# A change to a kernel

A Trainium2 kernel in raw Bass. Each change is traced through the code before it is run; then its result is given, and at the end why.

## The inputs

From the reference program:

~~~python
kernel_name = 'mk_xattn_seq_d1_seqx_r8_9db978'
~~~

The reference program's inputs, by name, type and shape:

~~~text
x: float32 [8, 56, 256]
ctx_2048: float32 [8, 1500, 256]
L0_xattn_ln1_scale: float32 [256]
L0_xattn_ln1_offset: float32 [256]
L0_xattn_wq1: float32 [256, 2048]
L0_xattn_bq1: float32 [2048]
L0_xattn_wk1: float32 [256, 2048]
L0_xattn_bk1: float32 [2048]
L0_xattn_wv1: float32 [256, 2048]
L0_xattn_bv1: float32 [2048]
L0_xattn_wo1: float32 [2048, 256]
L0_xattn_bo1: float32 [256]
L0_xattn_bias_k1: float32 [1, 1, 16, 128]
L0_xattn_bias_v1: float32 [1, 1, 16, 128]
L0_xattn_ln2_scale: float32 [256]
L0_xattn_ln2_offset: float32 [256]
L0_xattn_wq2: float32 [256, 2048]
L0_xattn_bq2: float32 [2048]
L0_xattn_wk2: float32 [256, 2048]
L0_xattn_bk2: float32 [2048]
L0_xattn_wv2: float32 [256, 2048]
L0_xattn_bv2: float32 [2048]
L0_xattn_wo2: float32 [2048, 256]
L0_xattn_bo2: float32 [256]
L0_xattn_bias_k2: float32 [1, 1, 16, 128]
L0_xattn_bias_v2: float32 [1, 1, 16, 128]
L0_xattn_ln_mlp_scale: float32 [256]
L0_xattn_ln_mlp_offset: float32 [256]
L0_xattn_w_fc1: float32 [256, 1024]
L0_xattn_b_fc1: float32 [1024]
L0_xattn_w_fc2: float32 [1024, 256]
L0_xattn_b_fc2: float32 [256]
~~~

## The kernel

This version passes the check below. Parts that the changes do not touch are left out, as marked.

~~~python
import concourse.bass as bass
from concourse import mybir
from contextlib import ExitStack
F32 = mybir.dt.float32
F32R = mybir.dt.float32r
ALU = mybir.AluOpType
ACT = mybir.ActivationFunctionType
X = mybir.AxisListType.X
ds = bass.ds
LAYERS, B, Q, D, H, K, T, F = 2, 8, 56, 256, 16, 128, 1500, 1024
P = 128
DC = D // P
ROWS = B * Q
RG = 4
RGP = ROWS // RG
FLAT = Q * H
TILES = FLAT // P
TQ = P // H
NT = B * TILES
CT = 125
XT = CT + 1
NCT = T // CT
PIECES = 4
PCT = NCT // PIECES
PT_COLS = T // PIECES
KEPT = (B - 1) * PIECES
BANK = 512
HALVES = 2
GT = (4, 3)
GROUPS = B * HALVES
STEPS = HALVES * NCT
LAYER_STEPS = B * STEPS
SUB_LAG, PV_LAG = 14, 17
RING = 4
NAT_STEPS = (9, 13, 17, 21)
TR_STEPS = (18, 22, 26, 30)
SPLIT_NEXT, SPLIT_SECOND = (12, 15), (0, 4)
QUARTER, QUARTERS = 32, 4
MOVES = QUARTERS * QUARTERS
TURNED = GROUPS - 1
TURN_STEP = 7
NAT_W = 2 * D + 2
FT = F // P
QUADS = H // 4
JOBS = 2 * H
SCALE = float(K) ** -0.5
LN_EPS = 1e-5
HI, LO = 0, 1
TERMS = ((HI, HI), (HI, LO), (LO, HI))
COL_LN = 0
COL_BQ = COL_LN + 3 * 2 * DC
COL_BV = COL_BQ + LAYERS * H
COL_B1 = COL_BV + LAYERS * H
N_COLS = COL_B1 + FT
INIT = 4
LN_CHAIN = 4
EXTRA = 80
LAST_HEAD = (H - 1) * TQ
def build(nc, x_rows, ctx_nat, ctx_tr, weights, cols, out_bias, head_rows, value_rows,
          ident_in, mask_in, pick_in, dk_rows, lb_flat, out):
    stack = ExitStack()
    with stack:
        place_at = [(nc.sbuf_base + 63) // 64 * 64]
        def sb(name, shape, dtype):
            size = 4
            for n in shape[1:]:
                size *= n
            at = place_at[0]
            place_at[0] += (size + 31) // 32 * 32
            return nc.alloc_sbuf_tensor_at(name, shape, dtype, offset=at)
        def sem(name):
            return stack.enter_context(nc.semaphore(name))
# ... lines 73 to 76 left out
        xres = sb("xres", [RGP, RG, D], F32)
        ident = sb("ident", [P, P], F32)
# ... lines 79 to 103 left out
        N_TR, N_NAT = DC * 2 * T, NCT * NAT_W
# ... lines 105 to 128 left out
        cs = [sb(f"cs{u}", [P, 2, ROWS], F32R) for u in range(4)]
# ... lines 130 to 142 left out
        ht32 = sb("ht32", [P, DC, ROWS], F32)
# ... lines 144 to 152 left out
        psum = stack.enter_context(nc.psum_tensor("psum", [P, 8 * BANK], F32))
        bank = [psum[:, i * BANK:(i + 1) * BANK] for i in range(8)]
        S_BANK = [bank[0], bank[1]]
        O_BANK = [bank[2 + j] for j in range(GT[0])]
        O_LAST = [bank[j] for j in range(GT[1])]
        NB_BANK, MT_BANK, OT_BANK = bank[6], bank[7], bank[7]
        OT_LAST = bank[1]
        PICK_BANK, LB_BANK, IDLE_BANK = bank[2], bank[4], bank[1]
        LN_BANK = [bank[7], bank[2]]
        Q_BANK = [bank[0], bank[1], bank[3], bank[4]]
        QP_BANK = [[bank[5], bank[6]], [bank[7], bank[2]]]
        C_BANK = [bank[0], bank[1], bank[7], bank[2]]
        Y_BANK = [bank[3], bank[4], bank[6], bank[5]]
        zeroed, filled = sem("zeroed"), sem("filled")
        x_in = [sem(f"x_in{g}") for g in range(RG)]
        tables_in, consts_in, bo_in = sem("tables_in"), sem("consts_in"), sem("bo_in")
        setup_step = sem("setup_step")
        cq_step, cq_ready, dv_ready = sem("cq_step"), sem("cq_ready"), sem("dv_ready")
        nat_in, tr_in = sem("nat_in"), sem("tr_in")
        nat_hi, nat_lo, tr_hi, tr_lo = sem("nat_hi"), sem("nat_lo"), sem("tr_hi"), sem("tr_lo")
        w_in = [sem(f"w_in{u}") for u in range(4)]
        w_hi, w_lo, w_used = sem("w_hi"), sem("w_lo"), sem("w_used")
# ... lines 175 to 178 left out
        ln_stats, ln_aggr, ln_chain, ln_pow = sem("ln_stats"), sem("ln_aggr"), sem("ln_chain"), sem("ln_pow")
        xn_ready, xt_mm = sem("xn_ready"), sem("xt_mm")
        h32_ready, h_hi, h_lo = sem("h32_ready"), sem("h_hi"), sem("h_lo")
        q_mm, q_hi, q_lo = sem("q_mm"), sem("q_hi"), sem("q_lo")
        qp_mm, qp_out = sem("qp_mm"), sem("qp_out")
        lb_mm, lb_rows_ready, lb_written = sem("lb_mm"), sem("lb_rows_ready"), sem("lb_written")
# ... lines 185 to 187 left out
        first_qs_hi, first_qs_lo = sem("first_qs_hi"), sem("first_qs_lo")
        most_qs_hi = sem("most_qs_hi")
        s_mm, copied, max_done = sem("s_mm"), sem("copied"), sem("max_done")
        mt_mm, max_ready, nb_mm = sem("mt_mm"), sem("max_ready"), sem("nb_mm")
        sub_done, exp_done, pt_lo, pv_mm = sem("sub_done"), sem("exp_done"), sem("pt_lo"), sem("pv_mm")
        rden_ready, pn_ready = sem("rden_ready"), sem("pn_ready")
        on_act, on_dve = sem("on_act"), sem("on_dve")
        ot_mm, ot_out, ot_last = sem("ot_mm"), sem("ot_out"), sem("ot_last")
        turned, moved = sem("turned"), sem("moved")
        pn_picked = sem("pn_picked")
        dv80_step, p80_hi, p80_lo = sem("dv80_step"), sem("p80_hi"), sem("p80_lo")
        pm_ready, oth_early, oth_hi, oth_lo = sem("pm_ready"), sem("oth_early"), sem("oth_hi"), sem("oth_lo")
        c_mm, c_hi, c_lo, g32_ready = sem("c_mm"), sem("c_hi"), sem("c_lo"), sem("g32_ready")
        y_mm, xb_ready, saved, x_ready = sem("y_mm"), sem("xb_ready"), sem("saved"), sem("x_ready")
        out_written = sem("out_written")
        settled = sem("settled")
        N_TABLES, N_CONSTS = 2, 2
        def settle(eng):
            eng.sem_inc(settled, 1)
        started_by = {
            "pe": [w_used, xt_mm, q_mm, qp_mm, lb_mm, s_mm, mt_mm, nb_mm, pv_mm, ot_mm, pn_picked, c_mm, y_mm],
            "act": [saved, w_hi, h_hi, q_hi, qp_out, most_qs_hi, first_qs_hi, copied, exp_done, on_act, ot_out,
                    p80_hi, oth_early, oth_hi, c_hi, g32_ready],
            "dve": [filled, x_ready, ln_stats, ln_aggr, ln_chain, xn_ready, h32_ready, h_lo, dk_ready, cq_step, cq_ready,
                    dv_ready, gp_ready, gp_used, q_lo, first_qs_lo, lb_rows_ready, nat_hi, tr_hi, max_done,
                    max_ready, sub_done, rden_ready, pn_ready, on_dve, ot_last, turned, moved, p80_lo,
                    oth_lo, c_lo, xb_ready],
            "pool": [zeroed, setup_step, nat_lo, tr_lo, w_lo, ln_pow, qs_hi, qs_lo, pt_lo, dv80_step, pm_ready],
        }
        def start(eng, name):
            for counter in started_by[name]:
                eng.sem_inc(counter, INIT)
        qt_tiles = qt[:].rearrange("p n c r -> p c n r")
        def head_rows_of(h):
            return qt[:].rearrange("p n c (h e) -> p c n h e", h=H, e=TQ)[:, :, :, ds(h, 1)].rearrange(
                "p c n a e -> p c n (a e)")
        def of_tiles(ap):
            return ap.rearrange("p (n r) -> p n r", r=P)
        def by_tile(ap):
            return ap.rearrange("p c (n e) -> p c n e", e=TQ)
        def ctx_tr_chunk(half, part, c):
            at = (half * 2 + part) * T + c * CT
            return ctx[:, at:at + CT]
        def keys_of(c):
            return XT if c == 0 else CT
        def ctx_nat_hi(c):
            at = N_TR + c * NAT_W
            return ctx[0:keys_of(c), at:at + D + 2]
        def ctx_nat_lo(c):
            at = N_TR + c * NAT_W + D + 2
            return ctx[0:keys_of(c), at:at + D]
        def as_f32(ap):
            return ap.bitcast(F32)
        def piece_views(p):
            nat = ctx[0:CT, ds(p * (PCT * NAT_W) + N_TR, PCT * NAT_W)].rearrange("p (t d) -> p t d", t=PCT)
            tr = ctx[:, 0:N_TR].rearrange("p (c h t) -> p c h t", c=DC, h=2)[:, :, :, ds(p * PT_COLS, PT_COLS)]
            return nat[:, :, 0:D], nat[:, :, D + 2:NAT_W], tr[:, :, HI], tr[:, :, LO]
        def slot(h, c):
            return slots[h][0:CT, c, :]
        def logits(h, c):
            return slots[h][0:keys_of(c), c, :]
        def split_weights(h, part, c):
            return pt[0:keys_of(c), part, c % RING, 0:GT[h] * P]
        def scores(h, k):
            return S_BANK[k % 2][0:CT, 0:GT[h] * P]
        def shift(h, c):
            return NB_BANK[0:keys_of(c), 0:GT[h] * P]
        def most_heads(ap):
            return ap.rearrange("p (n r) -> p n r", r=P)[:, :, 0:LAST_HEAD]
        def last_head(ap):
            return ap.rearrange("p c (n r) -> p c n r", r=P)[:, :, :, LAST_HEAD:P]
        def lagging(k, lag):
            i = k - lag
            h, c = divmod(i % STEPS, NCT)
            return i, h, c
        def batch_at(l, b):
            return b if l == 0 else b * -1 + (B - 1)
        def tiles_of(batch, h):
            return ds(batch * TILES + h * GT[0], GT[h])
        block = stack.enter_context(nc.Block())
        @block.sync
        def _(sp):
            def load_weight(job, u, products):
                sp.wait_ge(w_lo, INIT + job - 3)
                settle(sp)
                if products is not None:
                    sp.wait_ge(gp_ready, INIT + products)
                    settle(sp)
                sp.dma_start(w_raw[u][:], weights[ds(job, 1)].rearrange("a p n -> (a p) n")).then_inc(w_in[u], 16)
            def load_bias(m):
                sp.wait_ge(xb_ready, INIT + m * RG)
                sp.dma_start(bo[:], out_bias[m:m + 1, :].rearrange("a n -> (a n)").partition_broadcast(RGP)).then_inc(
                    bo_in, 16)
            def load_dk_first(m):
                sp.wait_ge(gp_used, INIT + m * H)
                sp.dma_start(dk_first[:], dk_rows[m:m + 1, 0:4 * K].rearrange(
                    "a n -> (a n)").partition_broadcast(P)).then_inc(dk_first_in, 16)
            def load_nat(batch, n, p):
                sp.wait_ge(nat_lo, INIT + n)
                settle(sp)
                sp.dma_start(nat_stage[:], ctx_nat[ds(batch, 1), ds(p, 1)].rearrange(
                    "a b t c d -> (a b t) c d")).then_inc(nat_in, 16)
            def load_tr(batch, n, p):
                sp.wait_ge(tr_lo, INIT + n)
                settle(sp)
                sp.dma_start(tr_stage[:], ctx_tr[ds(batch, 1), ds(p, 1)].rearrange(
                    "a b p c t -> (a b p) c t")).then_inc(tr_in, 16)
            for g in range(2):
                sp.dma_start(xres[:, g], x_rows[:, g]).then_inc(x_in[g], 16)
            sp.dma_start(hrow[:], head_rows).then_inc(hrow_in, 16)
            sp.dma_start(ident[:], ident_in).then_inc(tables_in, 16)
            sp.dma_start(col[:], cols).then_inc(tables_in, 16)
            sp.wait_ge(dk_ready, INIT + 1)
# ... lines 301 to 325 left out
                def extra_row(b, h):
                    return lb_flat[l:l + 1, ds(batch_at(l, b) * FLAT + h * GT[0] * P, GT[h] * P)]
                def load_extra(b, h, first):
                    if not first:
                        sp.wait_ge(mt_mm, INIT + l * GROUPS + b * 2 + (h - 1))
                        settle(sp)
                    sp.dma_start(t_max[h][CT:XT, :], extra_row(b, h)).then_inc(max_row_in[h], 16)
                    if not first:
                        sp.wait_ge(pt_lo, INIT + l * LAYER_STEPS + b * STEPS + (h * NCT - STEPS + 1))
                        settle(sp)
                    sp.dma_start(slots[h][CT:XT, 0, :], extra_row(b, h)).then_inc(slot_row_in[h], 16)
# ... lines 337 to 406 left out
            def weight_lo(job, u):
                pool.wait_ge(w_hi, INIT + job + 1)
                settle(pool)
                nc.gpsimd.tensor_tensor(w[u][:, LO, :], w_raw[u][:], as_f32(w[u][:, HI, :]),
                                        ALU.subtract).then_inc(w_lo, 1)
            def nat_part_lo(n, p):
                _, lo_part, _, _ = piece_views(p)
                hi_part = piece_views(p)[0]
                pool.wait_ge(nat_hi, INIT + n + 1)
                settle(pool)
                nc.gpsimd.tensor_tensor(lo_part, nat_stage[:], as_f32(hi_part), ALU.subtract).then_inc(nat_lo, 1)
            def tr_part_lo(n, p):
                hi_part, lo_part = piece_views(p)[2:]
                pool.wait_ge(tr_hi, INIT + n + 1)
                settle(pool)
                nc.gpsimd.tensor_tensor(lo_part, tr_stage[:], as_f32(hi_part), ALU.subtract).then_inc(tr_lo, 1)
            def split_q(b, h, half, n):
                src = qt_tiles[:, half, ds(b * TILES + h * GT[0], GT[h])]
                nc.gpsimd.tensor_copy(of_tiles(qs[h][:, HI, half]), src).then_inc(qs_hi, 1)
                pool.wait_ge(qs_hi, INIT + n + 1)
                settle(pool)
                nc.gpsimd.tensor_tensor(of_tiles(qs[h][:, LO, half]), src, of_tiles(as_f32(qs[h][:, HI, half])),
                                        ALU.subtract).then_inc(qs_lo, 1)
            def norm(m):
                pool.wait_ge(ln_chain, INIT + m * LN_CHAIN + 1)
                settle(pool)
                nc.gpsimd.tensor_tensor(ln_y[:], ln_v[:], minus_half[:], ALU.pow).then_inc(ln_pow, 1)
# ... lines 434 to 466 left out
                def weights_lo(b, i, h, c):
                    pool.wait_ge(exp_done, INIT + l * LAYER_STEPS + b * STEPS + (i + 1))
                    settle(pool)
                    nc.gpsimd.tensor_tensor(split_weights(h, LO, c), logits(h, c),
                                            as_f32(split_weights(h, HI, c)), ALU.subtract).then_inc(pt_lo, 1)
# ... lines 472 to 519 left out
                def mask_extra(h, s, free):
                    pool.wait_ge(c_mm, INIT + free)
                    settle(pool)
                    nc.gpsimd.tensor_tensor(pm[s][:], as_f32(p80[:]), mask[:, ds(h, 1)].to_broadcast([EXTRA, ROWS]),
                                            ALU.mult).then_inc(pm_ready, 1)
# ... lines 525 to 544 left out
        def _(pe):
            mm = nc.tensor.matmul
            def keep_busy(n):
                for _ in range(n):
                    mm(IDLE_BANK[:, 0:P], filler[:], filler[:], start=True, stop=True)
            def norm_transposes(m):
                for g in range(RG):
                    pe.wait_ge(xn_ready, INIT + m * RG + g + 1)
                    settle(pe)
                    for c in range(DC):
                        last = nc.tensor.transpose(LN_BANK[c][:, g * RGP:(g + 1) * RGP],
                                                   xn[:, g, c * P:(c + 1) * P], ident[0:RGP, 0:RGP])
                        if g == RG - 1:
                            last.then_inc(xt_mm, 1)
            def first_queries(m, n, job):
                def term(u, a, part, c):
                    return mm(Q_BANK[u][:, 0:ROWS], w[u][:, a, c * P:(c + 1) * P], ht[:, part, c, :],
                              start=(a, part, c) == (HI, HI, 0), stop=(part, c) == (LO, DC - 1))
                pe.wait_ge(w_hi, INIT + job + 2)
                for c in range(DC):
                    pe.wait_ge(h_hi, INIT + m * DC + c + 1)
                    for u in range(2):
                        term(u, HI, HI, c)
# ... lines 568 to 570 left out
                        term(u, LO, HI, c)
                for c in range(DC):
                    pe.wait_ge(h_lo, INIT + m * DC + c + 1)
                    for u in range(2):
                        last = term(u, HI, LO, c)
                        if c == DC - 1:
                            last.then_inc(q_mm, 1)
            def residual(m):
                pe.wait_ge(xb_ready, INIT + m * RG + RG)
                for g in range(RG):
                    mm(Y_BANK[g][0:RGP, 0:D], ident[0:RGP, 0:RGP], xres[:, g, :], start=True, stop=False)
            def project(out_bank, u, moving, ready, more):
                for m, terms in ((HI, (HI, LO)), (LO, (HI,))):
                    counter, value, step = ready[m]
                    for c in range(DC):
                        if c == 0 or step:
                            pe.wait_ge(counter, value + c * step)
                        for a in terms:
                            last = mm(out_bank, w[u][:, a, c * P:(c + 1) * P], moving(m, c),
                                      start=(m, c, a) == (HI, 0, HI), stop=(not more and (m, c) == (LO, DC - 1)))
                return last
            def h_ready(m):
                return (h_hi, INIT + m * DC + 1, 1), (h_lo, INIT + m * DC + 1, 1)
            def queries(u, n, job):
                pe.wait_ge(w_lo, INIT + job + 1)
                pe.wait_ge(q_lo, INIT + n - 3)
                project(Q_BANK[u][:, 0:ROWS], u, lambda m, c: ht[:, m, c, :], h_ready(l), False).then_inc(q_mm, 1)
            def carried_queries(u, n):
                bank_of = QP_BANK[u % 2]
                pe.wait_ge(qp_out, INIT + 2 * (n - 1))
                pe.wait_ge(q_lo, INIT + n + 1)
                for c in range(DC):
                    for a, m in TERMS:
                        last = mm(bank_of[c][:, 0:ROWS], w[u][:, a, D + c * P:D + (c + 1) * P], qh[u][:, m, :],
                                  start=(a, m) == (HI, HI), stop=(a, m) == (LO, HI))
                    last.then_inc(qp_mm if c == 0 else w_used, 1)
            def score_chunk(h, c, k, first_of=None):
                R = GT[h] * P
                terms = [(half, a, m) for half in range(DC) for a, m in TERMS]
                if first_of is not None:
                    terms = [(half, a, m) for m in (HI, LO) for half in range(DC) for a in (HI, LO)[:2 - m]]
                for half, a, m in terms:
                    if first_of is not None and (half, a) == (0, HI):
                        pe.wait_ge(first_qs_lo if m else first_qs_hi, INIT + first_of + 1)
                    last = mm(scores(h, k), ctx_tr_chunk(half, a, c), qs[h][:, m, half, 0:R],
                              start=(half, a, m) == terms[0], stop=(half, a, m) == terms[-1])
                last.then_inc(s_mm, 1)
            def max_transposes(h):
                for j in range(GT[h]):
                    last = nc.tensor.transpose(MT_BANK[:, j * XT:(j + 1) * XT], t_max[h][:, j * P:(j + 1) * P],
                                               ident[0:XT, 0:XT])
                last.then_inc(mt_mm, 1)
            def spread_max(h):
                for j in range(GT[h]):
                    last = nc.tensor.transpose(NB_BANK[0:XT, j * P:(j + 1) * P],
                                               mx_group[:, j:j + 1].to_broadcast([P, XT]), ident[:])
                last.then_inc(nb_mm, 1)
            def weighted_context(h, c, j, out_bank):
                hi, lo = (split_weights(h, a, c)[:, j * P:(j + 1) * P] for a in (HI, LO))
                mm(out_bank[:, 0:D + 2], hi, ctx_nat_hi(c), start=(c == 0), stop=False, skip_group_check=True)
                mm(out_bank[:, 0:D], hi, ctx_nat_lo(c), start=False, stop=False, skip_group_check=True)
                return mm(out_bank[:, 0:D + 2], lo, ctx_nat_hi(c), start=False, stop=(c == NCT - 1),
                          skip_group_check=True)
            def context_transposes(j0, j1, out_bank):
                n = j1 - j0
                for half in range(DC):
                    for j in range(j0, j1):
                        at = (half * n + (j - j0)) * P
                        last = nc.tensor.transpose(out_bank[:, at:at + P], on[:, j, half * P:(half + 1) * P], ident[:])
                last.then_inc(ot_mm, 1)
            def head_context(u, n, job, extra):
                s = u % 2
                pe.wait_ge(w_lo, INIT + job + 1)
                pe.wait_ge(c_lo, INIT + n - 3)
                if extra:
                    project(C_BANK[u][:, 0:ROWS], u, lambda m, c: oth[s][:, m, c, :],
                            ((oth_hi, INIT + n + 1, 0), (oth_lo, INIT + n + 1, 0)), True)
                    pe.wait_ge(pm_ready, INIT + n + 1)
                    mm(C_BANK[u][:, 0:ROWS], dv80[:], pm[s][:], start=False, stop=True).then_inc(c_mm, 1)
                else:
                    project(C_BANK[u][:, 0:ROWS], u, lambda m, c: ht[:, m, c, :], h_ready(LAYERS),
                            False).then_inc(c_mm, 1)
            def first_contexts(n, job):
                for u in range(2):
                    pe.wait_ge(w_lo, INIT + job + u + 1)
                    pe.wait_ge(c_lo, INIT + n + u - 3)
                    project(C_BANK[u][:, 0:ROWS], u, lambda m, c, u=u: oth[u][:, m, c, :],
                            ((oth_hi, INIT + n + u + 1, 0), (oth_lo, INIT + n + u + 1, 0)), True)
                for u in range(2):
                    pe.wait_ge(pm_ready, INIT + n + u + 1)
                    mm(C_BANK[u][:, 0:ROWS], dv80[:], pm[u][:], start=False, stop=True).then_inc(c_mm, 1)
            def row_group(u, g, first, last_head):
                rows = slice(g * RGP, (g + 1) * RGP)
                for a, m in TERMS:
                    last = mm(Y_BANK[g][0:RGP, 0:D], cs[u][:, a, rows], w[u][:, m, D:2 * D],
                              start=first and (a, m) == (HI, HI), stop=last_head and (a, m) == (LO, HI))
                return last
            def output_rows(u, n, first):
                pe.wait_ge(c_lo, INIT + n + 1)
                for g in range(RG):
                    last = row_group(u, g, first, False)
                last.then_inc(w_used, 1)
            def last_output_rows(n):
                pe.wait_ge(c_lo, INIT + n + 1)
                for g in range(2):
                    row_group(2, g, False, False)
                pe.wait_ge(c_lo, INIT + n + 2)
                for g in range(2):
                    row_group(3, g, False, True).then_inc(y_mm, 1)
                for g in range(2, RG):
                    row_group(2, g, False, False)
                    last = row_group(3, g, False, True)
                    if g == 2:
                        last.then_inc(y_mm, 1)
                last.then_inc(w_used, 2)
            def output_quad(n, job, extra, first, last_quad):
                for u in range(4):
                    if extra and first and u == 0:
                        output_rows(0, n, False)
                        head_context(2, n + 2, job + 2, True)
                    elif not (last_quad and u >= 2):
                        head_context((u + 2) % 4, n + (u + 2), job + (u + 2), extra)
                        output_rows(u, n + u, first and u == 0)
                if last_quad:
                    last_output_rows(n + 2)
            start(pe, "pe")
            pe.wait_ge(filled, INIT + 1)
            keep_busy(12)
            pe.wait_ge(tables_in, 16 * N_TABLES)
            norm_transposes(0)
            keep_busy(4)
            for l in range(LAYERS):
                def extra_logits():
                    pe.wait_ge(gp_used, INIT + (l + 1) * H)
                    settle(pe)
                    pe.wait_ge(q_lo, INIT + (l + 1) * H)
                    for c in range(DC):
                        last = mm(LB_BANK[0:H, 0:ROWS], g_cols[:, c, :], ht32[:, c, :],
                                  start=(c == 0), stop=(c == DC - 1))
                    last.then_inc(lb_mm, 1)
                def query_quad(quad, first_quad, last_quad):
                    for u in range(4):
                        ahead = u + 2 if first_quad and u == 0 else u + 1
                        if not (last_quad and u == 3) and not (first_quad and u == 1):
                            queries(ahead % 4, l * H + quad * 4 + ahead, l * JOBS + quad * 4 + ahead)
                        carried_queries(u, l * H + quad * 4 + u)
                first_queries(l, l * H, l * JOBS)
                pe.wait_ge(saved, INIT + l * RG)
                query_quad(0, True, False)
                with pe.Fori(1, QUADS - 1) as quad:
# ... lines 721 to 739 left out
                def batch_steps(b, first, tail):
                    for k in range(PV_LAG if tail else STEPS):
# ... lines 742 to 759 left out
                        if c == 1 and (h == 1 or not first) and k < NCT + (0 if tail else 2):
                            pe.wait_ge(max_ready, INIT + group)
                            pe.wait_ge(sub_done, INIT + (group - 1) * NCT)
                            spread_max(1 - h)
                batch_steps(0, True, False)
                with pe.Fori(1, B) as b:
                    batch_steps(b, False, False)
                batch_steps(B, False, True)
                pe.wait_ge(on_act, INIT + (l + 1) * (2 * GROUPS) - 2)
                pe.wait_ge(on_dve, INIT + (l + 1) * (3 * B) - 1)
                residual(l)
                pe.wait_ge(on_act, INIT + (l + 1) * (2 * GROUPS) - 1)
                pe.wait_ge(on_dve, INIT + (l + 1) * (3 * B))
                context_transposes(0, 2, OT_BANK)
                pe.wait_ge(on_act, INIT + (l + 1) * (2 * GROUPS))
                context_transposes(2, GT[1], OT_LAST)
                pe.wait_ge(consts_in, 16 * N_CONSTS)
                pe.wait_ge(pn_ready, INIT + (l + 1) * GROUPS)
                settle(pe)
                for j in range(TQ):
                    last = mm(PICK_BANK[0:EXTRA, j * NT:(j + 1) * NT], pick[:, j, :], pn_extra[:],
                              start=(j == 0), stop=True, skip_group_check=True)
                last.then_inc(pn_picked, 1)
                heads, jobs = l * H, l * JOBS + H
                first_contexts(heads, jobs)
                output_quad(heads, jobs, True, True, False)
                with pe.Fori(1, QUADS - 1) as quad:
                    output_quad(heads + quad * 4, jobs + quad * 4, True, False, False)
                output_quad(heads + 4 * (QUADS - 1), jobs + 4 * (QUADS - 1), True, False, True)
                keep_busy(15)
                norm_transposes(l + 1)
                keep_busy(4)
            for u in range(2):
                head_context(u, LAYERS * H + u, LAYERS * JOBS + u, False)
            output_quad(LAYERS * H, LAYERS * JOBS, False, True, False)
            output_quad(LAYERS * H + 4, LAYERS * JOBS + 4, False, False, True)
        @block.scalar
        def _(act):
            go = nc.scalar.activation
            def weight_hi(job, u, n_raw):
                act.wait_ge(w_in[u], n_raw * 16 + 16)
                act.wait_ge(w_used, INIT + job - 3)
                go(w[u][:, HI, :], w_raw[u][:], ACT.Copy).then_inc(w_hi, 1)
            def norm(m):
                at = m * (2 * DC) + COL_LN
                act.wait_ge(xt_mm, INIT + m * DC + DC)
                go(ht[:, HI, 0, :], LN_BANK[0][:, 0:ROWS], ACT.Identity, bias=col[:, ds(at + DC, 1)],
                   scale=col[:, ds(at, 1)]).then_inc(h_hi, 1)
                act.wait_ge(h32_ready, INIT + m * DC + 1)
                go(ht[:, HI, 1, :], ht32[:, 1, :], ACT.Copy).then_inc(h_hi, 1)
            for g in range(2, RG):
                act.dma_start(xres[:, g], x_rows[:, g]).then_inc(x_in[g], 16)
            for u in range(2):
                act.dma_start(w_raw[u][:], weights[u]).then_inc(w_in[u], 16)
# ... lines 814 to 816 left out
            for u in range(4):
                act.wait_ge(w_in[u], 16)
                go(w[u][:, HI, :], w_raw[u][:], ACT.Copy).then_inc(w_hi, 1)
                if u == 1:
                    act.wait_ge(tables_in, 16 * N_TABLES)
                    norm(0)
            for l in range(LAYERS):
                first_at = batch_at(l, 0) * TILES
                def query_hi(u, h):
                    act.wait_ge(q_mm, INIT + l * H + h + 1)
                    go(qh[u][:, HI, :], Q_BANK[u][:, 0:ROWS], ACT.Identity,
                       bias=col[:, ds(l * H + h + COL_BQ, 1)]).then_inc(q_hi, 1)
# ... lines 829 to 853 left out
                def weights_hi(b, i, h, c):
                    act.wait_ge(sub_done, INIT + l * LAYER_STEPS + b * STEPS + (i + 1))
                    act.wait_ge(pv_mm, INIT + l * LAYER_STEPS + b * STEPS + (i + 1 - RING))
                    go(split_weights(h, HI, c), logits(h, c), ACT.Exp)
                    go(logits(h, c), logits(h, c), ACT.Exp).then_inc(exp_done, 1)
                def normalized(b, h, out_banks):
                    act.wait_ge(pn_ready, INIT + l * GROUPS + b * 2 + (h + 1))
                    act.wait_ge(turned, INIT + l * TURNED + b * 2 + h)
                    for j in range(0, GT[h], 2):
                        go(on[:, j], out_banks[j][:, 0:D], ACT.Copy,
                           scale=rden[:, ds(batch_at(l, b) * TILES + (h * GT[0] + j), 1)]).then_inc(on_act, 1)
# ... lines 865 to 897 left out
                go(qt_tiles[:, :, last_at - GT[1]:last_at - 1],
                   OT_BANK[:, 0:DC * 2 * P].rearrange("p (c n r) -> p c n r", c=DC, r=P), ACT.Copy).then_inc(ot_out, 1)
                act.wait_ge(ot_out, INIT + l + 1)
                act.wait_ge(ot_last, INIT + l + 1)
                act.wait_ge(moved, INIT + (l + 1) * (TURNED * MOVES * 16))
                for s in range(2):
                    go(by_tile(oth[s][:, HI])[:, :, late], head_rows_of(s)[:, :, late],
                       ACT.Copy).then_inc(oth_hi, 1)
                act.wait_ge(pn_picked, INIT + l + 1)
                go(p80[:].rearrange("p (t e) -> p t e", e=TQ), PICK_BANK[0:EXTRA, 0:ROWS].rearrange(
                    "p (e t) -> p t e", e=TQ), ACT.Copy).then_inc(p80_hi, 1)
                def context_hi(h, s, free):
                    act.wait_ge(c_mm, INIT + free)
                    go(by_tile(oth[s][:, HI]), head_rows_of(h), ACT.Copy).then_inc(oth_hi, 1)
                def head_context(u, h):
                    act.wait_ge(c_mm, INIT + l * H + h + 1)
                    go(cs[u][:, HI, :], C_BANK[u][:, 0:ROWS], ACT.Identity,
                       bias=col[:, ds(l * H + h + COL_BV, 1)]).then_inc(c_hi, 1)
                for u in range(2):
                    head_context(u, u)
                    context_hi(u + 2, u, l * H + (u + 1))
                def output_quad(quad, first_quad, last_quad):
                    for u in range(4):
                        if first_quad and u == 0:
                            weight_hi(l * JOBS + (H + 4), 0, l * 8 + 5)
                        if not (last_quad and u >= 2):
                            head_context((u + 2) % 4, quad * 4 + (u + 2))
                        if not last_quad:
                            context_hi(quad * 4 + (u + 4), u % 2, l * H + quad * 4 + (u + 3))
                        if not (first_quad and u == 0):
                            weight_hi(l * JOBS + quad * 4 + (H + 4 + u), u, l * 8 + quad + 5)
                output_quad(0, True, False)
                with act.Fori(1, QUADS - 1) as quad:
                    output_quad(quad, False, False)
                output_quad(QUADS - 1, False, True)
                for g in range(RG):
                    act.wait_ge(xn_ready, INIT + (l + 1) * RG + g + 1)
                    go(xres[:, g, :], Y_BANK[g][0:RGP, 0:D], ACT.Copy).then_inc(saved, 1)
                norm(l + 1)
            def gelu(f):
                n = LAYERS * H + f
                act.wait_ge(c_mm, INIT + n + 1)
                act.wait_ge(c_lo, INIT + n - 1)
                go(g32[f % 2][:], C_BANK[f % 4][:, 0:ROWS], ACT.Gelu,
                   bias=col[:, COL_B1 + f:COL_B1 + f + 1]).then_inc(g32_ready, 1)
                act.wait_ge(g32_ready, INIT + f + 1)
                go(cs[f % 4][:, HI, :], g32[f % 2][:], ACT.Copy).then_inc(c_hi, 1)
            for f in range(FT):
                gelu(f)
                if 2 <= f < 6:
                    weight_hi(LAYERS * JOBS + (f + 2), f - 2, LAYERS * 8 + 1)
        @block.vector
        def _(dve):
            V = nc.vector
            def rows_of(m, g):
                return Y_BANK[g][0:RGP, 0:D] if m else xres[:, g, :]
            def statistics(m, g):
                V.bn_stats(ln_stat[:, g, :], rows_of(m, g)).then_inc(ln_stats, 1)
            def aggregate(m, g):
                dve.wait_ge(ln_stats, INIT + m * RG + g + 1)
                V.bn_aggr(ln_mv[:, g, :], ln_stat[:, g, :]).then_inc(ln_aggr, 1)
            def norm(m, while_waiting, while_turning):
                base = m * LN_CHAIN
                dve.wait_ge(ln_aggr, INIT + m * RG + RG)
                V.tensor_scalar(ln_v[:], ln_mv[:, :, 1], LN_EPS, None, ALU.add).then_inc(ln_chain, 1)
                while_waiting()
                dve.wait_ge(ln_pow, INIT + m + 1)
                V.scalar_tensor_tensor(ln_t[:], ln_v[:], -0.5, ln_y[:], ALU.mult, ALU.mult).then_inc(ln_chain, 1)
                dve.wait_ge(ln_chain, INIT + base + 2)
                V.tensor_tensor(ln_u[:], ln_t[:], ln_y[:], ALU.mult).then_inc(ln_chain, 1)
                dve.wait_ge(ln_chain, INIT + base + 3)
                V.scalar_tensor_tensor(ln_r[:], ln_u[:], 1.5, ln_y[:], ALU.add, ALU.mult).then_inc(ln_chain, 1)
                dve.wait_ge(ln_chain, INIT + base + 4)
                for g in range(RG):
                    V.tensor_scalar(xn[:, g, :], rows_of(m, g), ln_mv[:, g, 0:1], ln_r[:, g:g + 1],
                                    ALU.subtract, ALU.mult).then_inc(xn_ready, 1)
                while_turning()
                if m == 0:
                    dve.wait_ge(tables_in, 16 * N_TABLES)
                for c in (1, 0):
                    dve.wait_ge(xt_mm, INIT + m * DC + DC)
                    if c == 0:
                        dve.wait_ge(h_hi, INIT + m * DC + 1)
                    at = m * (2 * DC) + (COL_LN + c)
                    V.tensor_scalar(ht32[:, c, :], LN_BANK[c][:, 0:ROWS], col[:, ds(at, 1)], col[:, ds(at + DC, 1)],
                                    ALU.mult, ALU.add).then_inc(h32_ready, 1)
                dve.wait_ge(h32_ready, INIT + m * DC + DC)
                for c in range(DC):
                    dve.wait_ge(h_hi, INIT + m * DC + c + 1)
                    V.tensor_tensor(ht[:, LO, c, :], ht32[:, c, :], as_f32(ht[:, HI, c, :]),
                                    ALU.subtract).then_inc(h_lo, 1)
            def add_bias(m):
                dve.wait_ge(bo_in, m * 16 + 16)
                dve.wait_ge(saved, INIT + m * RG)
                for g in range(RG):
                    V.tensor_tensor(xres[:, g, :], xres[:, g, :], bo[:], ALU.add).then_inc(xb_ready, 1)
            def nat_part_hi(n, p):
                hi_part = piece_views(p)[0]
                dve.wait_ge(nat_in, n * 16 + 16)
                V.tensor_copy(hi_part, nat_stage[:]).then_inc(nat_hi, 1)
            def tr_part_hi(n, p):
                hi_part = piece_views(p)[2]
                dve.wait_ge(tr_in, n * 16 + 16)
                V.tensor_copy(hi_part, tr_stage[:]).then_inc(tr_hi, 1)
            def rows_complete(n, jobs, g):
                if g < RG - 1:
                    dve.wait_ge(y_mm, INIT + n * (RG - 1) + g + 1)
                else:
                    dve.wait_ge(w_used, INIT + jobs)
            def output_statistics(m, jobs):
                for g in range(RG):
                    rows_complete(m - 1, jobs, g)
                    statistics(m, g)
                    if g > 0:
                        aggregate(m, g - 1)
                aggregate(m, RG - 1)
            def output_sum():
                dve.wait_ge(xb_ready, INIT + LAYERS * RG + RG)
                for g in range(RG):
                    rows_complete(LAYERS, LAYERS * JOBS + FT, g)
                    V.tensor_tensor(xres[:, g, :], Y_BANK[g][0:RGP, 0:D], xres[:, g, :], ALU.add).then_inc(x_ready, 1)
            def key_bias_product(m, h, u, n_raw, first):
                s = u % 2
                dk = dk_first[:, u * K:(u + 1) * K] if first else dk_rest[:, ds((h - 4) * K, K)]
                dve.wait_ge(w_in[u], n_raw * 16 + 16)
                V.tensor_tensor(g_prod[s][:], w_raw[u][:, 0:DC * K].rearrange("p (c k) -> p c k", c=DC),
                                dk.rearrange("p (a k) -> p a k", a=1).to_broadcast([P, DC, K]),
                                ALU.mult).then_inc(gp_ready, 1)
                dve.wait_ge(gp_ready, INIT + m * H + h + 1)
                V.tensor_reduce(g_cols[:, :, ds(h, 1)], g_prod[s][:], X, ALU.add).then_inc(gp_used, 1)
            def bias_differences():
                dve.wait_ge(dk_ready, INIT + 1)
                V.tensor_tensor(hprod[:], hdiff[:], hrow[:, 2], ALU.mult).then_inc(cq_step, 1)
                dve.wait_ge(cq_step, INIT + 1)
                V.tensor_reduce(cq[:], hprod[:], X, ALU.add).then_inc(cq_ready, 1)
            def value_difference():
                dve.wait_ge(vrow_in, 3 * 16)
                V.tensor_tensor(dv[:], vrow[:, 0], vrow[:, 1], ALU.subtract).then_inc(dv_ready, 1)
# ... lines 1036 to 1045 left out
            for l in range(LAYERS):
                first_at = batch_at(l, 0) * TILES
                def query_lo(u, h):
                    dve.wait_ge(q_hi, INIT + l * H + h + 1)
                    V.scalar_tensor_tensor(qh[u][:, LO, :], Q_BANK[u][:, 0:ROWS], col[:, ds(l * H + h + COL_BQ, 1)],
                                           as_f32(qh[u][:, HI, :]), ALU.add, ALU.subtract).then_inc(q_lo, 1)
                def query_quad(quad, first_quad, last_quad):
                    for u in range(4):
                        h = quad * 4 + u
                        if not (last_quad and u == 3) and not (first_quad and u == 0):
                            query_lo((u + 1) % 4, quad * 4 + (u + 1))
                        if not (first_quad and u < 2) and not (last_quad and u >= 2):
                            key_bias_product(l, quad * 4 + (u + 2), (u + 2) % 4, l * 8 + quad + (u + 2) // 4, False)
                        if l == 0 and u == 1:
                            nat_part_hi(quad, quad)
                        if l == 0 and u == 3:
                            tr_part_hi(quad, quad)
# ... lines 1063 to 1087 left out
                def shifted(b, i, h, c):
                    if c == 0:
                        dve.wait_ge(copied, INIT + l * LAYER_STEPS + b * STEPS + (i + NCT))
                        dve.wait_ge(slot_row_in[h], (l * B + b) * 16 + (i // STEPS + 1) * 16)
                        dve.wait_ge(nb_mm, INIT + l * GROUPS + b * 2 + (i // NCT + 1))
                    V.tensor_tensor(logits(h, c), logits(h, c), shift(h, c), ALU.subtract).then_inc(sub_done, 1)
                def chunk_max(b, k, h, c):
                    done = (l * GROUPS + b * 2 + h) * (NCT - 1)
                    dve.wait_ge(s_mm, INIT + l * LAYER_STEPS + b * STEPS + (k + 1))
                    if c == 1:
                        dve.wait_ge(copied, INIT + l * LAYER_STEPS + b * STEPS + k)
                        before = slot(h, 0)
                    else:
                        dve.wait_ge(max_done, INIT + done + (c - 1))
                        before = t_max[h][0:CT]
                    V.tensor_tensor(t_max[h][0:CT], scores(h, k), before, ALU.max).then_inc(max_done, 1)
                def group_max(b, h):
                    group = l * GROUPS + b * 2 + h
                    n = GT[h]
                    dve.wait_ge(mt_mm, INIT + group + 1)
                    V.tensor_reduce(mx_group[:, 0:n], MT_BANK[:, 0:n * XT].rearrange("p (j t) -> p j t", j=n),
                                    X, ALU.max).then_inc(max_ready, 1)
# ... lines 1110 to 1122 left out
                def turn_context(b, h):
                    dve.wait_ge(on_act, INIT + l * (2 * GROUPS) + b * 4 + (2 * h + 2))
                    dve.wait_ge(on_dve, INIT + l * (3 * B) + b * 3 + (2 + h))
                    dve.wait_ge(moved, INIT + (l * TURNED + b * 2 + h) * (MOVES * 16))
                    V.transpose(turn[:, 0:GT[h]], on[:, 0:GT[h]]).then_inc(turned, 1)
# ... lines 1128 to 1159 left out
                def early_lo(s):
                    dve.wait_ge(oth_early, INIT + l * 2 + s + 1)
                    V.tensor_tensor(by_tile(oth[s][:, LO])[:, :, early], head_rows_of(s)[:, :, early],
                                    by_tile(as_f32(oth[s][:, HI]))[:, :, early], ALU.subtract)
# ... lines 1164 to 1174 left out
                def context_lo(h, s):
                    dve.wait_ge(oth_hi, INIT + l * H + h + 1)
                    V.tensor_tensor(by_tile(oth[s][:, LO]), head_rows_of(h), by_tile(as_f32(oth[s][:, HI])),
                                    ALU.subtract).then_inc(oth_lo, 1)
                def head_context(u, h):
                    dve.wait_ge(c_hi, INIT + l * H + h + 1)
                    V.scalar_tensor_tensor(cs[u][:, LO, :], C_BANK[u][:, 0:ROWS], col[:, ds(l * H + h + COL_BV, 1)],
                                           as_f32(cs[u][:, HI, :]), ALU.add, ALU.subtract).then_inc(c_lo, 1)
# ... lines 1183 to 1189 left out
                def output_quad(quad, last_quad):
                    for u in range(4):
                        if last_quad and l + 1 < LAYERS:
                            if u == 0:
                                dve.wait_ge(dk_first_in, (l + 1) * 16 + 16)
                            key_bias_product(l + 1, u, u, (l + 1) * 8, True)
                        if not (last_quad and u >= 2):
                            head_context((u + 2) % 4, quad * 4 + (u + 2))
                        if not last_quad:
                            context_lo(quad * 4 + (u + 4), u % 2)
# ... lines 1200 to 1211 left out
def kernel(**inputs):
# ... lines 1213 to 1216 left out
    def both(name):
        return np.stack([a[f"{name}1"], a[f"{name}2"]])
    def wide(wm):
        return wm.reshape(DC, P, -1, P).transpose(2, 1, 0, 3).reshape(-1, P, D)
    def pack(first, second):
        return np.concatenate([first, second], axis=2)
# ... lines 1223 to 1255 left out
    aps = {k: nc.dram_tensor(k, v.shape, F32, kind="ExternalInput").ap() for k, v in arrays.items()}
    out = nc.dram_tensor("out_rows", (RGP, RG, D), F32, kind="ExternalOutput").ap()
    dk_rows = nc.dram_tensor("dk_rows", (LAYERS, H * K), F32, kind="Internal").ap()
    lb_flat = nc.dram_tensor("lb_flat", (LAYERS, NT * P), F32, kind="Internal").ap()
# ... lines 1260 to 1263 left out
~~~

## The check

Each version is built for the chip and then run in the instruction-level simulator with its race detector on. The run must end, and the outputs must be finite and agree with the reference within bounds. A version can fail by a data race, a semaphore race, a deadlock, NaN or inf, wrong values, a read of memory that it has not written, or a refusal by the build. The simulator fills memory that was never written with NaN and refuses most reads of bytes that still belong to an earlier tile. The race detector takes semaphore waits and drains, with what follows from them, as order. Queue order serves between TensorE's matmuls and transposes, except in the row-tile case below; on another engine it does not order a compute instruction's write after an earlier compute instruction's read, whatever the distance. It also counts as data races, when nothing orders them, two engines on one PSUM bank and 32-partition quadrant, reads included; two matmuls from different row tiles of one tiling mode into one bank and quadrant; and two Pool instructions in which different Q7 cores both read or both write the same 16 partitions, the cores being counted from each operand's start partition. A wait on an engine's compute instruction covers its earlier compute instructions. Most reads of SBUF or PSUM bytes last written under another tensor's name are refused, padding included.

## Change 1, to the kernel above

~~~diff
--- before.py
+++ after.py
@@ -162,6 +162,8 @@
         Q_BANK = [bank[0], bank[1], bank[3], bank[4]]
         QP_BANK = [[bank[5], bank[6]], [bank[7], bank[2]]]
         C_BANK = [bank[0], bank[1], bank[7], bank[2]]
+        YT_BANK = [bank[6], bank[5]]
+        ROW_BANK = [bank[3], bank[4]]
         Y_BANK = [bank[3], bank[4], bank[6], bank[5]]
         zeroed, filled = sem("zeroed"), sem("filled")
         x_in = [sem(f"x_in{g}") for g in range(RG)]
@@ -198,19 +200,21 @@
         dv80_step, p80_hi, p80_lo = sem("dv80_step"), sem("p80_hi"), sem("p80_lo")
         pm_ready, oth_early, oth_hi, oth_lo = sem("pm_ready"), sem("oth_early"), sem("oth_hi"), sem("oth_lo")
         c_mm, c_hi, c_lo, g32_ready = sem("c_mm"), sem("c_hi"), sem("c_lo"), sem("g32_ready")
-        y_mm, xb_ready, saved, x_ready = sem("y_mm"), sem("xb_ready"), sem("saved"), sem("x_ready")
+        y_mm, yt_mm, yt_act, yt_dve, rows_mm = (
+            sem("y_mm"), sem("yt_mm"), sem("yt_act"), sem("yt_dve"), sem("rows_mm"))
+        xb_ready, saved, x_ready = sem("xb_ready"), sem("saved"), sem("x_ready")
         out_written = sem("out_written")
         settled = sem("settled")
         N_TABLES, N_CONSTS = 2, 2
         def settle(eng):
             eng.sem_inc(settled, 1)
         started_by = {
-            "pe": [w_used, xt_mm, q_mm, qp_mm, lb_mm, s_mm, mt_mm, nb_mm, pv_mm, ot_mm, pn_picked, c_mm, y_mm],
-            "act": [saved, w_hi, h_hi, q_hi, qp_out, most_qs_hi, first_qs_hi, copied, exp_done, on_act, ot_out,
+            "pe": [w_used, xt_mm, q_mm, qp_mm, lb_mm, s_mm, mt_mm, nb_mm, pv_mm, ot_mm, pn_picked, c_mm, y_mm, yt_mm, rows_mm],
+            "act": [saved, yt_act, w_hi, h_hi, q_hi, qp_out, most_qs_hi, first_qs_hi, copied, exp_done, on_act, ot_out,
                     p80_hi, oth_early, oth_hi, c_hi, g32_ready],
             "dve": [filled, x_ready, ln_stats, ln_aggr, ln_chain, xn_ready, h32_ready, h_lo, dk_ready, cq_step, cq_ready,
                     dv_ready, gp_ready, gp_used, q_lo, first_qs_lo, lb_rows_ready, nat_hi, tr_hi, max_done,
-                    max_ready, sub_done, rden_ready, pn_ready, on_dve, ot_last, turned, moved, p80_lo,
+                    max_ready, sub_done, rden_ready, pn_ready, on_dve, yt_dve, ot_last, turned, moved, p80_lo,
                     oth_lo, c_lo, xb_ready],
             "pool": [zeroed, setup_step, nat_lo, tr_lo, w_lo, ln_pow, qs_hi, qs_lo, pt_lo, dv80_step, pm_ready],
         }
@@ -264,6 +268,8 @@
             return b if l == 0 else b * -1 + (B - 1)
         def tiles_of(batch, h):
             return ds(batch * TILES + h * GT[0], GT[h])
+        def layer_rows(g):
+            return ROW_BANK[g // 2][0:RGP, g % 2 * D:(g % 2 + 1) * D]
         block = stack.enter_context(nc.Block())
         @block.sync
         def _(sp):
@@ -577,8 +583,10 @@
                             last.then_inc(q_mm, 1)
             def residual(m):
                 pe.wait_ge(xb_ready, INIT + m * RG + RG)
-                for g in range(RG):
-                    mm(Y_BANK[g][0:RGP, 0:D], ident[0:RGP, 0:RGP], xres[:, g, :], start=True, stop=False)
+                for half in range(DC):
+                    for g in range(RG):
+                        mm(YT_BANK[half][:, g * RGP:(g + 1) * RGP], xres[:, g, half * P:(half + 1) * P],
+                           ident[0:RGP, 0:RGP], start=(g == 0), stop=False)
             def project(out_bank, u, moving, ready, more):
                 for m, terms in ((HI, (HI, LO)), (LO, (HI,))):
                     counter, value, step = ready[m]
@@ -683,15 +691,45 @@
                     if g == 2:
                         last.then_inc(y_mm, 1)
                 last.then_inc(w_used, 2)
+            def output_half(u, half, last_head):
+                for a, m in TERMS:
+                    last = mm(YT_BANK[half][:, 0:ROWS], w[u][:, m, D + half * P:D + (half + 1) * P], cs[u][:, a, :],
+                              start=False, stop=last_head and (a, m) == (LO, HI))
+                return last
+            def output_cols(u, n):
+                pe.wait_ge(c_lo, INIT + n + 1)
+                for half in range(DC):
+                    last = output_half(u, half, False)
+                last.then_inc(w_used, 1)
+            def last_output_cols(n):
+                pe.wait_ge(c_lo, INIT + n + 1)
+                for half in range(DC):
+                    output_half(2, half, False)
+                pe.wait_ge(c_lo, INIT + n + 2)
+                output_half(3, 0, True).then_inc(yt_mm, 1)
+                output_half(3, 1, True).then_inc(w_used, 2)
+            def turn_back(l):
+                for half, copied_by in enumerate((yt_act, yt_dve)):
+                    pe.wait_ge(copied_by, INIT + l + 1)
+                    for g in range(RG):
+                        last = nc.tensor.transpose(layer_rows(g)[:, half * P:(half + 1) * P],
+                                                   ht32[:, half, g * RGP:(g + 1) * RGP], ident[:])
+                        if half == DC - 1:
+                            last.then_inc(rows_mm, 1)
             def output_quad(n, job, extra, first, last_quad):
                 for u in range(4):
                     if extra and first and u == 0:
-                        output_rows(0, n, False)
+                        output_cols(0, n)
                         head_context(2, n + 2, job + 2, True)
                     elif not (last_quad and u >= 2):
                         head_context((u + 2) % 4, n + (u + 2), job + (u + 2), extra)
-                        output_rows(u, n + u, first and u == 0)
-                if last_quad:
+                        if extra:
+                            output_cols(u, n + u)
+                        else:
+                            output_rows(u, n + u, first and u == 0)
+                if last_quad and extra:
+                    last_output_cols(n + 2)
+                elif last_quad:
                     last_output_rows(n + 2)
             start(pe, "pe")
             pe.wait_ge(filled, INIT + 1)
@@ -786,6 +824,8 @@
                 with pe.Fori(1, QUADS - 1) as quad:
                     output_quad(heads + quad * 4, jobs + quad * 4, True, False, False)
                 output_quad(heads + 4 * (QUADS - 1), jobs + 4 * (QUADS - 1), True, False, True)
+                keep_busy(3)
+                turn_back(l)
                 keep_busy(15)
                 norm_transposes(l + 1)
                 keep_busy(4)
@@ -930,9 +970,11 @@
                 with act.Fori(1, QUADS - 1) as quad:
                     output_quad(quad, False, False)
                 output_quad(QUADS - 1, False, True)
+                act.wait_ge(yt_mm, INIT + l + 1)
+                go(ht32[:, 0, :], YT_BANK[0][:, 0:ROWS], ACT.Copy).then_inc(yt_act, 1)
                 for g in range(RG):
-                    act.wait_ge(xn_ready, INIT + (l + 1) * RG + g + 1)
-                    go(xres[:, g, :], Y_BANK[g][0:RGP, 0:D], ACT.Copy).then_inc(saved, 1)
+                    act.wait_ge(xn_ready, INIT + (l + 1) * RG + g // 2 * 2 + 2)
+                    go(xres[:, g, :], layer_rows(g), ACT.Copy).then_inc(saved, 1)
                 norm(l + 1)
             def gelu(f):
                 n = LAYERS * H + f
@@ -950,7 +992,7 @@
         def _(dve):
             V = nc.vector
             def rows_of(m, g):
-                return Y_BANK[g][0:RGP, 0:D] if m else xres[:, g, :]
+                return layer_rows(g) if m else xres[:, g, :]
             def statistics(m, g):
                 V.bn_stats(ln_stat[:, g, :], rows_of(m, g)).then_inc(ln_stats, 1)
             def aggregate(m, g):
@@ -999,14 +1041,16 @@
                 hi_part = piece_views(p)[2]
                 dve.wait_ge(tr_in, n * 16 + 16)
                 V.tensor_copy(hi_part, tr_stage[:]).then_inc(tr_hi, 1)
-            def rows_complete(n, jobs, g):
+            def rows_complete(jobs, g):
                 if g < RG - 1:
-                    dve.wait_ge(y_mm, INIT + n * (RG - 1) + g + 1)
+                    dve.wait_ge(y_mm, INIT + g + 1)
                 else:
                     dve.wait_ge(w_used, INIT + jobs)
             def output_statistics(m, jobs):
+                dve.wait_ge(w_used, INIT + jobs)
+                V.tensor_copy(ht32[:, 1, :], YT_BANK[1][:, 0:ROWS]).then_inc(yt_dve, 1)
                 for g in range(RG):
-                    rows_complete(m - 1, jobs, g)
+                    dve.wait_ge(rows_mm, INIT + (m - 1) * RG + g + 1)
                     statistics(m, g)
                     if g > 0:
                         aggregate(m, g - 1)
@@ -1014,7 +1058,7 @@
             def output_sum():
                 dve.wait_ge(xb_ready, INIT + LAYERS * RG + RG)
                 for g in range(RG):
-                    rows_complete(LAYERS, LAYERS * JOBS + FT, g)
+                    rows_complete(LAYERS * JOBS + FT, g)
                     V.tensor_tensor(xres[:, g, :], Y_BANK[g][0:RGP, 0:D], xres[:, g, :], ALU.add).then_inc(x_ready, 1)
             def key_bias_product(m, h, u, n_raw, first):
                 s = u % 2
~~~

### Trace

1. The diff in order.
- Bank names: `YT_BANK` = banks 6, 5; `ROW_BANK` = banks 3, 4. `Y_BANK` stays 3, 4, 6, 5.
- Semaphores: `yt_mm`, `rows_mm` (PE), `yt_act` (ACT), `yt_dve` (DVE), each added to its engine's start list.
- `layer_rows(g)`: bank 3 for g = 0, 1 and bank 4 for g = 2, 3, columns 0:256 or 256:512, 112 partitions.
- `residual`: writes the transposed residual into banks 6 and 5.
- `output_half`, `output_cols`, `last_output_cols`, `turn_back`: new PE code; `output_quad` picks by `extra`.
- `keep_busy(3)` and `turn_back(l)` before the layer's tail.
- ACT: copies bank 6 to `ht32[:, 0]`; the saves read `layer_rows` under paired waits.
- DVE: copies bank 5 to `ht32[:, 1]`; statistics wait on `rows_mm`; `rows_complete` loses its `n`.

2. Is the residual legal and well formed? ROWS = 448 and RGP = 112. Each matmul takes `xres[:, g, half*P:...]` as [112, 128] stationary and the identity [112, 112] as moving, giving [128, 112] at columns 0, 112, 224, 336. The group ends at column 448, below 512. `start=(g == 0)` clears the whole bank's bits in all four quadrants; g = 1, 2, 3 find clear bits on their columns and overwrite. The Trainium skill's PSUM page allows exactly this idiom for disjoint columns. Afterwards all 448 columns have set bits, so `output_half` with `start=False` adds. Other calls here pass `skip_group_check=True` and these do not; what that check demands is not printed, so a small doubt remains.

3. Does the transposed projection compute the same sum? `w[u][:, m, D+half*P:...]` is [128, 128], `cs[u][:, a, :]` is [128, 448], and the result is [128 output features, 448 rows]. The old form was its transpose with the same `TERMS`. Heads 0..15 are each added once: u = 0 in the special arm, others in the ordinary arm, and the last two in `last_output_cols`. Values agree.

4. Are banks 5 and 6 free when the residual is written? The waits around `residual(l)` are untouched, and both banks were in its old set with partitions 0:112, so the same four quadrants. Banks 3 and 4 are now first written later, in `turn_back`, after further waits on `on_act` and `on_dve`. Some tail code of those readers is left out, but the change does not bring any access earlier.

5. Counts of `w_used` and `yt_mm`. `output_cols` gives 1 per head for 14 heads and `last_output_cols` gives 2, as before. `yt_mm` rises once per layer, matching `INIT + l + 1`. It sits on the last matmul into bank 6; the following matmuls go to bank 5. ACT's copy of bank 6 therefore meets no PE write there. DVE reads bank 5 after `w_used` reaches `jobs`, which is the last bank-5 matmul.

6. Is `ht32` free to be overwritten? Its readers before the new copies are `extra_logits` on PE, the split on DVE and the ACT copy of half 1. PE passed `h_lo` and `h_hi` waits and its own `lb_mm` matmuls before `yt_mm` and the last `w_used`, and a wait on PE's instruction covers its earlier ones. The next norm writes `ht32` only after `xt_mm`, which PE issues after `turn_back`. This is ordered.

7. `keep_busy` writes bank 1, which is `C_BANK[1]`. Its last reader is the DVE split for u = 1, and PE waited for `c_lo` beyond it. No overlap with banks 5 and 6.

8. `turn_back` by hand, layer 0. Half 0: PE waits `yt_act` ≥ 5, then transposes g = 0 (bank 3, 0:128), g = 1 (bank 3, 256:384), g = 2 and g = 3 (bank 4). Half 1: PE waits `yt_dve` ≥ 5, then
 - g = 0: bank 3, columns 128:256, `rows_mm` 4 → 5;
 - g = 1: bank 3, columns 384:512, `rows_mm` → 6;
 - g = 2: bank 4, columns 128:256, → 7;
 - g = 3: bank 4, columns 384:512, → 8.
There is no PE wait between these four transposes.

9. What does DVE do meanwhile? `dve.wait_ge(rows_mm, INIT + (m - 1) * RG + g + 1)` with m = 1, g = 0 waits for 5. It then runs `V.bn_stats(ln_stat[:, 0, :], layer_rows(0))`, which reads bank 3, partitions 0:112, columns 0:256. The question is whether the g = 1 transpose into bank 3 is ordered against this read. The increment to 5 is carried by the g = 0 transpose, so it covers that instruction and earlier PE work only. The g = 1 transpose comes later in PE's queue and waits for nothing from DVE. Neither side orders the pair.

10. Do disjoint columns save it? No. The Trainium skill's PSUM page states that a TensorE write and a VectorE read on one bank and quadrant collide even at disjoint columns, and the check counts this pair. In the old code each row group had its own bank, so per-g release was safe. The same happens again at g = 2 in bank 4, where DVE released at 7 reads beside the g = 3 transpose.

11. The ACT side: `g // 2 * 2 + 2` makes ACT wait until DVE has normalized both groups of a bank, so ACT reads bank 3 while DVE is at most in bank 4. That closes the ACT–DVE pair. The next layer's queries into banks 3 and 4 come after `saved`.

12. The final stage: `y_mm` now rises only in `last_output_rows`, three times, so `INIT + g + 1` is right with separate banks. Its first matmuls into banks 3 and 4 follow a `c_lo` that DVE reaches only after ACT's saves.

13. Weighing: the values, counts and waits elsewhere appear sound, and nothing points to a deadlock. The unordered pair in steps 8 to 10 exists on every schedule, first in layer 0: PE transposes group 1 into bank 3 while DVE's statistics of group 0 read bank 3. A refusal over the group check is only a remote alternative. The forecast is a data race by PSUM bank conflict.

Verdict before the run: it fails with a data race (chance of passing: 4 in 100).

### Result

The version failed with a data race.

~~~text
PsumBankConflict: PSUM bank conflict (core 0): DVE READ(psum) and the earlier PE WRITE(psum) both use PSUM bank 3, partitions 0-31, and nothing orders them: the earlier instruction is PE instruction #3737 and engine DVE is only synchronized with PE instructions through #3736.
Prior Instruction I-4384 :  PE Matmult out=[dt.float32@psum_set+1920:[[4096, 112], [1, 128]]] in=[dt.float32@ident_53_set:[[128, 128], [1, 128]], dt.float32@ht32_113_set+560:[[896, 128], [1, 112]]] start_tensor_calc=True stop_tensor_calc=True is_transpose=True tile_size=(128, 128) tile_position=(0, 0)  update:S[rows_mm]++1
Current Instruction I-9201 : DVE BNStats wait:S[rows_mm]>=5 out=[dt.float32@ln_stat_65_set:[[24, 112], [1, 6]]] in=[dt.float32@psum_set+1536:[[4096, 112], [1, 256]]]  update:S[ln_stats]++1
~~~

## Trying a fix

Steps 8 to 10 found this fault. Instruction #3737 is the group 1 transpose into bank 3 (offset 1920 = 1536 + 384). `BNStats` waits only for `S[rows_mm]>=5`, which covers #3736, the group 0 transpose. Statistics must wait for both groups of a bank.

~~~diff
--- before.py
+++ after.py
@@ -1051,5 +1051,5 @@
                 V.tensor_copy(ht32[:, 1, :], YT_BANK[1][:, 0:ROWS]).then_inc(yt_dve, 1)
                 for g in range(RG):
-                    dve.wait_ge(rows_mm, INIT + (m - 1) * RG + g + 1)
+                    dve.wait_ge(rows_mm, INIT + (m - 1) * RG + g // 2 * 2 + 2)
                     statistics(m, g)
                     if g > 0:
~~~

In layer 0 groups 0 and 1 now wait for 6 and groups 2 and 3 for 8, so each bank has its last transpose before DVE reads it; layer 1 adds 4. PE reaches these counts without needing the statistics, so no cycle arises. Later transposes go to bank 4, then to banks 7 and 2. ACT's saves are already paired by bank. What remains is a fault in the unprinted lines that the early stop hid. Chance of passing: 90 in 100.

The patched version passed the check.

The run confirms that a wait for both groups of a bank closes the pair, in bank 4 as in bank 3; the patched version was not run on a chip. The patch cures the fault and adds no more order than two groups in one bank need. It gives up the overlap of group 0's statistics with group 1's last transpose, and of group 2's with group 3's. The change's bank layout stays whole.

## Why change 1 failed

The rule is in both the check and the PSUM page of the Trainium skill: engines are kept apart per bank and 32-partition quadrant, whatever the columns. Before the change each row group had a bank of its own in `Y_BANK[g]`, so a release per group followed the last write to that group's bank.

On a chip the overlap would harm: the skill page reports `PSUM_COLLISION` (status 1004) and mostly wrong read data for a TensorE write against a VectorE read, disjoint columns included. This kernel on a chip: not run.

The trace in hindsight. Steps 8 to 10 decided it: the increments 5 to 8, the wait for 5, which covers PE's work only through the g = 0 transpose, and the bank rule that ignores columns.

The doubt in step 2 over calls without `skip_group_check=True` is settled: the patched version keeps them and passed. Step 5 takes the value behind "`w_used` reaches `jobs`" from a caller that is left out, and step 12's `c_lo` in the final stage rests on left-out DVE code; the patched version keeps both and passed. The second instance in step 10, in bank 4, has the same cause and is closed by the same line, which waits for 8 there in layer 0. The paired wait of step 11 already had this form on the ACT side.

To carry over. When a change packs several separately released results into one PSUM bank, check each consumer's read against every access that another engine makes to the same bank and quadrant, not only to its own columns. Each such access must be ordered before the read, as by the wait added here, or after it, as by a wait of the other engine on the consumer.
